# A change to a kernel

A Trainium2 kernel in raw Bass. Each change is traced through the code before it is run; then its result is given, and at the end why.

## The inputs

From the reference program:

~~~python
kernel_name = 'mk_sandwich_d1_jaxref_r4_3895c6'
_drawn_inputs = setup_inputs
def setup_inputs(seed: int=0):
    np.random.seed(seed)
    _w = jnp.asarray
    def _L0_attn_setup():
        import jax, jax.numpy as jnp
        import numpy as np
        import math
        B, S, D = (4, 512, 256)
        H = 16
        HD = D // H
        DL = 64
        LAMBDA_DECAY = 0.01
        key = jax.random.key(seed)
        ks = jax.random.split(key, 8)
        sc = lambda fan_in: 1.0 / math.sqrt(fan_in)
        return {'x': jax.random.normal(ks[0], (B, S, D), dtype=jnp.float32), 'W_q': jax.random.normal(ks[1], (D, D), dtype=jnp.float32) * sc(D), 'W_k': jax.random.normal(ks[2], (D, D), dtype=jnp.float32) * sc(D), 'W_v': jax.random.normal(ks[3], (D, D), dtype=jnp.float32) * sc(D), 'W_o': jax.random.normal(ks[4], (D, D), dtype=jnp.float32) * sc(D), 'W_down_kv': jax.random.normal(ks[5], (D, DL), dtype=jnp.float32) * sc(D), 'W_up_k': jax.random.normal(ks[6], (DL, D), dtype=jnp.float32) * sc(DL), 'W_up_v': jax.random.normal(ks[7], (DL, D), dtype=jnp.float32) * sc(DL)}
    _L0_attn_in = _L0_attn_setup()
    def _L0_ffn_setup():
        import jax, jax.numpy as jnp
        import numpy as np
        HIDDEN = 256
        N_ROUTED = 16
        N_SHARED = 2
        TOP_K = 2
        MID_R = HIDDEN // 4
        MID_S = HIDDEN // 2
        key = jax.random.key(seed)
        ks = jax.random.split(key, 8)
        s = 0.02
        return {'x': jax.random.normal(ks[0], (2, 256, HIDDEN), dtype=jnp.float32), 'router_w': jax.random.normal(ks[1], (HIDDEN, N_ROUTED), dtype=jnp.float32) * s, 'wg_r': jax.random.normal(ks[2], (N_ROUTED, HIDDEN, MID_R), dtype=jnp.float32) * s, 'wu_r': jax.random.normal(ks[3], (N_ROUTED, HIDDEN, MID_R), dtype=jnp.float32) * s, 'wd_r': jax.random.normal(ks[4], (N_ROUTED, MID_R, HIDDEN), dtype=jnp.float32) * s, 'wg_s': jax.random.normal(ks[5], (N_SHARED, HIDDEN, MID_S), dtype=jnp.float32) * s, 'wu_s': jax.random.normal(ks[6], (N_SHARED, HIDDEN, MID_S), dtype=jnp.float32) * s, 'wd_s': jax.random.normal(ks[7], (N_SHARED, MID_S, HIDDEN), dtype=jnp.float32) * s}
    _L0_ffn_in = _L0_ffn_setup()
    _d = {'L0_attn_x': _L0_attn_in['x'], 'L0_attn_W_q': _L0_attn_in['W_q'], 'L0_attn_W_k': _L0_attn_in['W_k'], 'L0_attn_W_v': _L0_attn_in['W_v'], 'L0_attn_W_o': _L0_attn_in['W_o'], 'L0_attn_W_down_kv': _L0_attn_in['W_down_kv'], 'L0_attn_W_up_k': _L0_attn_in['W_up_k'], 'L0_attn_W_up_v': _L0_attn_in['W_up_v'], 'L0_ffn_router_w': _L0_ffn_in['router_w'], 'L0_ffn_wg_r': _L0_ffn_in['wg_r'], 'L0_ffn_wu_r': _L0_ffn_in['wu_r'], 'L0_ffn_wd_r': _L0_ffn_in['wd_r'], 'L0_ffn_wg_s': _L0_ffn_in['wg_s'], 'L0_ffn_wu_s': _L0_ffn_in['wu_s'], 'L0_ffn_wd_s': _L0_ffn_in['wd_s']}
    _x0 = _d['L0_attn_x']
    _d['L0_attn_x'] = jax.random.normal(jax.random.fold_in(jax.random.key(seed), 1), (2, 2048, 256), dtype=_x0.dtype)
    del _x0
    return _d
def setup_inputs(seed=0):
    import zlib
    import numpy as np
    out = dict(_drawn_inputs(seed))
    spreads = {}
    factors = {}
    for name, (base, spread) in spreads.items():
        noise = np.random.default_rng([zlib.crc32(name.encode()), seed]).standard_normal(out[name].shape)
        drawn = base * np.exp(spread * noise) if base else spread * noise
        out[name] = jnp.asarray(drawn.astype(out[name].dtype))
    for name, factor in factors.items():
        out[name] = (out[name] * factor).astype(out[name].dtype)
    return out
~~~

## The kernel

This version passes the check below. Parts that the changes do not touch are left out, as marked.

~~~python
import numpy as np
import concourse.bass as bass
from concourse import mybir
from contextlib import ExitStack
F32 = mybir.dt.float32
U32 = mybir.dt.uint32
I32 = mybir.dt.int32
BF16 = mybir.dt.bfloat16
F32R = mybir.dt.float32r
ALU = mybir.AluOpType
ACT = mybir.ActivationFunctionType
AX = mybir.AxisListType
P = 128
B, S, D = 2, 2048, 256
T = B * S
H, HD = 16, 16
# ... lines 17 to 20 left out
KT = S // P
CH = 512
QC = S // CH
CT = CH // P
NB = T // CH
NE, MR = 16, 64
# ... lines 27 to 29 left out
LN_EPS = 1e-5
# ... lines 31 to 39 left out
ROWS_X = NE * S
FLAGS = 936
def aligned(at):
    return (at + 31) // 32 * 32
def emit(nc, io):
    ctx = ExitStack()
    with ctx:
# ... lines 47 to 52 left out
        small = sb("small", [P, 2096])
# ... lines 54 to 60 left out
        part = sb("part", [P, 2, 2, 3, CH], BF16)
        work_at = aligned(nc.sbuf_base)
        work = sb("work", [P, 17408])
        K_st = nc.alloc_sbuf_tensor_at("K_st", [P, 2, 2, S], F32R, offset=stack_at)
        Q_st = nc.alloc_sbuf_tensor_at("Q_st", [P, 2, 2, S // 2], F32R, offset=work_at + 4 * 3 * S)
        ps = ctx.enter_context(nc.psum_tensor("ps", [P, 8, CH], F32))
        dram = lambda n, s: nc.dram_tensor(n, s, F32, kind="Internal").ap()
        attn_dram = dram("attn_dram", [T, D])
        halves_dram = nc.dram_tensor("halves_dram", [4, B * H, HD, 2, S], F32, kind="Internal").ap()
        xs_dram = [dram(f"xs_dram{b}", [ROWS_X, D]) for b in range(B)]
        y_dram = [dram(f"y_dram{b}", [NT * P, D]) for b in range(B)]
        parts_dram = nc.dram_tensor("parts_dram", [4, 3, B * H, HD, S], BF16, kind="Internal").ap()
        common = dict(nc=nc, io=io, sem=sem, ident=ident, xT=xT, V_all=V_all, decay=decay, small=small,
# ... lines 74 to 82 stand in the diff
            nc.all_engine_barrier()
            common["sem"] = lambda n: nc.alloc_semaphore("s_" + n)
            prologue_shifted(**common)
            layer(**common, attend=attention_shifted)
def carve(t, at, *shape):
    n = int(np.prod(shape))
    v = t[:, at:at + n]
    names = "abcd"[:len(shape)]
    if len(shape) > 1:
        v = v.rearrange(f"p ({' '.join(names)}) -> p {' '.join(names)}", **{k: s for k, s in zip(names[1:], shape[1:])})
    return v
def diagonal_masks(small):
    return carve(small, 1840, P), carve(small, 1968, P)
def chunk_at(c):
    return slice(c * CH, (c + 1) * CH) if isinstance(c, int) else bass.ds(c * CH, CH)
# ... lines 98 to 101 left out
def load_stack(sp, stack, parts_dram, m, par, done):
    for kind in range(4):
        src = parts_dram[kind].rearrange("i h d s -> i (h d) s")[:, bass.ds(m * HD, HD)]
        for pt, row, count in ((0, 0, 3), (1, 3, 2), (2, 5, 1)):
            parts = src[pt:pt + 1].to_broadcast([count, HD, S]) if kind < 2 else src[0:count]
            sp.dma_start(stack[row * HD:(row + count) * HD, par, kind, :], parts).then_inc(done, 16)
def store_halves(sp, halves_dram, part, rows, c, which, done):
    at = (c % 2) * (S // 2) + (c // 2) * CH if which == 0 else c * CH
    cols = slice(at, at + CH) if isinstance(at, int) else bass.ds(at, CH)
# ... lines 111 to 138 left out
def prologue(nc, io, sem, ident, xT, V_all, decay, small, w_qk, w_unit, K_st, Q_st, work, ps, halves_dram, **_):
# ... lines 140 to 151 left out
    bn = carve(small, 0, NB, CT, 6)
    mv = carve(small, 192, NB, CT, 2)
    ve = carve(small, 256, NB, CT)
    rs = carve(small, 288, NB, CT)
    mhalf = carve(small, 320, CT)
    neg_mean = carve(small, 324, NB, CT)
    shift = carve(small, 356, NB, CT)
# ... lines 159 to 163 left out
    late_keys = [sem(f"p_late_keys{c}") for c in range(QC)]
# ... lines 165 to 168 left out
    stats, aggr, var_eps, rstd, xn_ready = sem("stats"), sem("aggr"), sem("var_eps"), sem("rstd"), sem("xn_ready")
# ... lines 170 to 175 left out
    with nc.Block() as block:
        @block.sync
        def _(sp):
# ... lines 179 to 192 left out
            for mask, dst in enumerate(diagonal_masks(small)):
                sp.dma_start(dst, io["c_diag"][mask]).then_inc(dec_in, 16)
            for n in range(4, NB):
                load_block(n)
            for k in range(2 * QC):
                sp.wait_ge(prep_sb, k + 1)
                c, which = divmod(k, 2)
                store_halves(sp, halves_dram, part, slice(0, P), c, which, parts_out[which])
# ... lines 201 to 211 left out
        def _(pool):
            nc.gpsimd.memset(mhalf, -0.5).then_inc(half_set, 1)
# ... lines 214 to 218 left out
            for n in range(NB):
                pool.wait_ge(var_eps, n + 1)
                nc.gpsimd.tensor_tensor(rs[:, n], ve[:, n], mhalf, ALU.pow).then_inc(shift_c, 1)
                pool.wait_ge(shift_c, n + 1)
                nc.gpsimd.tensor_tensor(shift[:, n], neg_mean[:, n], rs[:, n], ALU.mult).then_inc(rstd, 1)
# ... lines 224 to 228 left out
            for k in range(NB - 3, 2 * QC):
                low_parts(k)
            pool.wait_ge(xn_ready, NB)
# ... lines 232 to 236 left out
        def _(dve):
# ... lines 238 to 255 left out
            nc.vector.tensor_tensor(w_kv, w_k, w_v, ALU.add).then_inc(kv_sum, 1)
            nc.vector.tensor_copy(w_qk[:, 0], w_q)
            for n in range(NB):
# ... lines 259 to 261 left out
                i.then_inc(stats, 1)
                dve.wait_ge(stats, n + 1)
                for j in range(CT):
                    i = nc.vector.bn_aggr(mv[:, n, j], bn[:, n, j])
                i.then_inc(aggr, 1)
                dve.wait_ge(aggr, n + 1)
                nc.vector.tensor_scalar(neg_mean[:, n], mv[:, n, :, 0], -1.0, None, ALU.mult)
                nc.vector.tensor_scalar(ve[:, n], mv[:, n, :, 1], LN_EPS, None, ALU.add).then_inc(var_eps, 1)
# ... lines 270 to 277 left out
            for k in range(NB - 3, 2 * QC):
                prepare(k)
        @block.tensor
        def _(pe):
# ... lines 282 to 305 left out
            for n in range(NB):
# ... lines 307 to 309 left out
                for j in range(CT):
                    if j % 2 == 0 and n >= 1:
                        pe.wait_ge(v_sb, 2 * (n - 1) + j // 2 + 1)
                    if j == 2 and n < NB - 1:
# ... lines 314 to 331 left out
        def _(act):
# ... lines 333 to 336 left out
            def normalise(n):
                act.wait_ge(rstd, n + 1)
# ... lines 339 to 356 left out
            for n in range(NB):
                values(n, 0)
                if n < NB - 1:
                    turned(n + 1)
                if n < NB - 2:
# ... lines 362 to 364 left out
            for a in range(2):
                load_first_keys(act, K_st, halves_dram, 1, a, late_keys[1])
    return late_keys
def attention(nc, sem, ident, xT, V_all, decay, small, w_qk, w_unit, K_st, Q_st, work, ps, attn_dram, halves_dram, first_block, late_keys, **_):
# ... lines 369 to 374 left out
    dmask, _ = diagonal_masks(small)
# ... lines 376 to 380 left out
    flags = carve(small, FLAGS, B * H // 2 + 1).bitcast(I32)
# ... lines 382 to 396 left out
    chunk = lambda c: slice(c * CH, (c + 1) * CH)
# ... lines 398 to 419 left out
        at = s * P % HALF
# ... lines 421 to 429 left out
    with nc.Block() as block:
        @block.sync
        def _(sp):
# ... lines 433 to 436 left out
            def pair(it, prep, first, last):
                for par in range(2):
# ... lines 439 to 444 left out
                    if not end:
                        wait(sp, "sc_ps", n * NHALF)
                        if not first or par:
# ... lines 448 to 450 left out
                    if par == 0 and not first:
# ... lines 452 to 461 left out
            for c in range(2, QC):
                for a in range(2):
                    load_first_keys(sp, K_st, halves_dram, c, a, late_keys[c])
# ... lines 465 to 469 left out
        def _(pool):
# ... lines 471 to 477 left out
            def pair(it, prep, first, last):
# ... lines 479 to 494 left out
        def _(dve):
# ... lines 496 to 530 left out
            def set_flag():
# ... lines 532 to 534 left out
                nc.vector.tensor_scalar(flags[:, 0:1], bound_new[:, 0:1], SAFE, None, ALU.is_gt).then_inc(flag, 1)
            def pair(it, prep, first, last):
                for par in range(2):
                    n = it * 2 + par
                    idle = ACC + 1 - par
                    for s in range(NSTEP):
                        mask(n, s)
                        if s == 2 and not (first and par == 0):
                            copy_sums(n - 1, 1 - par)
                        if s == 5 and not (first and par == 0):
# ... lines 545 to 563 left out
        def _(pe):
# ... lines 565 to 571 left out
            def scores(par, n, s, half):
                wait(pe, "exp_done", halves_done(n, s, half))
                for q0, w, a in score_pieces(s, half):
                    c = q0 // CH
                    tile = slice(c % 2 * TILE_ROWS, (c % 2 + 1) * TILE_ROWS)
# ... lines 577 to 591 left out
            def pair(it, prep, first, last):
                for par in range(2):
# ... lines 594 to 597 left out
                    if not (first and par == 0):
                        wait(pe, "stk" + str(par), (it + par) * (16 * HALVES_DMAS))
                    for s in range(NSTEP):
                        if first and par == 0 and s and s % CT == 0:
                            pe.wait_ge(late_keys[s // CT], 16 * 8)
# ... lines 603 to 605 left out
                        elif not (first and par == 0):
                            products(1 - par, n - 1, NSTEP - 2 + s)
                        scores(par, n, s, 1)
                        if s == 4 and not (first and par == 0):
                            transposes(n - 1, 1 - par)
                        if par == 0 and prep:
                            at = ((it // PPU + 1) // KD) * S + (it % PPU) * CH
                            if s == 7:
                                wait(pe, "w", it + 1)
                                if not first:
# ... lines 616 to 635 left out
        def _(act):
            first_block["scalar_start"](act)
            prime(act, "exp_done")
            def pair(it, prep, first, last):
# ... lines 640 to 664 left out
def prologue_shifted(nc, io, sem, ident, xT, V_all, decay, small, w_qk, w_unit, stack, part, work, ps, parts_dram, **_):
# ... lines 666 to 677 left out
    bn = carve(small, 0, NB, CT, 6)
    mv = carve(small, 192, NB, CT, 2)
    ve = carve(small, 256, NB, CT)
    rs = carve(small, 288, NB, CT)
    mhalf = carve(small, 320, CT)
    neg_mean = carve(small, 324, NB, CT)
# ... lines 684 to 691 left out
    stats, aggr, var_eps, rstd, xn_ready = sem("stats"), sem("aggr"), sem("var_eps"), sem("rstd"), sem("xn_ready")
# ... lines 693 to 698 left out
    with nc.Block() as block:
        @block.sync
        def _(sp):
# ... lines 702 to 730 left out
        def _(pool):
            nc.gpsimd.memset(mhalf, -0.5).then_inc(half_set, 1)
            pool.wait_ge(half_set, 1)
            for n in range(NB):
                pool.wait_ge(var_eps, n + 1)
                nc.gpsimd.tensor_tensor(rs[:, n], ve[:, n], mhalf, ALU.pow).then_inc(shift_c, 1)
                pool.wait_ge(shift_c, n + 1)
                nc.gpsimd.tensor_tensor(shift[:, n], neg_mean[:, n], rs[:, n], ALU.mult).then_inc(rstd, 1)
# ... lines 739 to 741 left out
                if n >= NB - 4:
                    if n == NB - 4:
                        pool.wait_ge(w_set, 1)
                    pool.wait_ge(rstd, n + 1)
# ... lines 746 to 748 left out
                    pool.wait_ge(rows_set, n - (NB - 4) + 1)
        @block.vector
        def _(dve):
# ... lines 752 to 775 left out
            nc.vector.tensor_tensor(w_kv, w_k, w_v, ALU.add).then_inc(kv_sum, 1)
            nc.vector.tensor_copy(w_qk[:, 0], w_q)
            for n in range(NB):
# ... lines 779 to 781 left out
                i.then_inc(stats, 1)
                dve.wait_ge(stats, n + 1)
# ... lines 784 to 788 left out
                nc.vector.tensor_scalar(ve[:, n], mv[:, n, :, 1], LN_EPS, None, ALU.add).then_inc(var_eps, 1)
# ... lines 790 to 800 left out
        def _(pe):
# ... lines 802 to 825 left out
            for n in range(NB):
# ... lines 827 to 829 left out
                for j in range(CT):
                    if j % 2 == 0 and n >= 1:
                        pe.wait_ge(v_sb, 2 * (n - 1) + j // 2 + 1)
                    if j == 2 and n < NB - 1:
# ... lines 834 to 851 left out
        def _(act):
# ... lines 853 to 856 left out
            def normalise(n):
                act.wait_ge(rstd, n + 1)
# ... lines 859 to 864 left out
            for n in range(NB):
                if n < NB - 1:
# ... lines 867 to 876 left out
def attention_shifted(nc, sem, ident, xT, V_all, decay, small, w_qk, w_unit, stack, part, work, ps, attn_dram, parts_dram, first_block, **_):
# ... lines 878 to 895 left out
    flags = carve(small, FLAGS, B * H // 2 + 1).bitcast(I32)
# ... lines 897 to 912 left out
    chunk = lambda c: slice(c * CH, (c + 1) * CH)
    def guarded(eng, slot, body, counts):
        eng.wait_ge(mneg_set, 1)
        wait(eng, "flag", slot + 1)
        flag = eng.value_load(flags[0:1, slot:slot + 1] if isinstance(slot, int) else flags[0:1, bass.ds(slot, 1)], min_val=0, max_val=1)
        with eng.If(flag == 1):
            body()
        with eng.Else():
            for name, count in counts.items():
                eng.sem_inc(s_[name], count)
# ... lines 923 to 949 left out
    with nc.Block() as block:
        @block.sync
        def _(sp):
# ... lines 953 to 963 left out
            def pair(it, prep, first, last):
                for par in range(2):
                    n = it * 2 + par
                    end = last and par
                    if not end:
                        wait(sp, "sc_ps", n * NHALF)
                        if not first:
# ... lines 971 to 973 left out
                    if par == 0 and not first:
# ... lines 975 to 995 left out
        def _(pool):
# ... lines 997 to 1013 left out
            def place_diagonal(n, par, kt):
# ... lines 1015 to 1017 left out
                at = slice(kt * P, (kt + 1) * P)
# ... lines 1019 to 1021 left out
            def pair(it, prep, first, last):
# ... lines 1023 to 1038 left out
        def _(dve):
            first_block["vector_start"](dve)
            prime(dve, *"proj_free prep_link prep_sb o_sb rden_sb att_sb d_sb mx_mul mx_red mx_all mx_neg mx_link mx_part z_add bd bd_link flag".split())
            def prepare(c, which, k, bank):
                at = slice(c * CH, (c + 1) * CH) if isinstance(c, int) else bass.ds(c * CH, CH)
# ... lines 1044 to 1059 left out
            def set_flag(slot):
# ... lines 1061 to 1063 left out
                at = flags[:, slot:slot + 1] if isinstance(slot, int) else flags[:, bass.ds(slot, 1)]
# ... lines 1065 to 1085 left out
            def maxima(m, par, bank):
# ... lines 1087 to 1111 left out
                for c in range(QC):
                    wait(dve, "z_ps", m * QC + c + 1)
                    nc.vector.tensor_tensor(diag_s[:, par, chunk(c)], diag_s[:, par, chunk(c)], ps[:, bank], ALU.add).then_inc(s_["z_add"], 1)
# ... lines 1115 to 1121 left out
            def pair(it, prep, first, last):
                for par in range(2):
                    n = it * 2 + par
                    idle = ACC + 1 - par
                    if not (first and par == 0):
# ... lines 1127 to 1142 left out
        def _(pe):
# ... lines 1144 to 1203 left out
            def pair(it, prep, first, last):
                for par in range(2):
# ... lines 1206 to 1209 left out
                    for s in range(NSTEP):
# ... lines 1211 to 1213 left out
                        elif not (first and par == 0):
                            products(1 - par, n - 1, NSTEP - 2 + s)
                        scores(par, n, s, 1)
                        if s == 2 and not (first and par == 0):
                            transposes(n - 1, 1 - par)
                        if par == 0 and prep:
                            at = ((it // PPU + 1) // KD) * S + (it % PPU) * CH
                            if s == 4:
                                wait(pe, "w", it + 1)
                                if not first:
# ... lines 1224 to 1228 left out
                        if s >= NSTEP - QC - 1 and s < NSTEP - 1 and not end:
# ... lines 1230 to 1232 left out
                            else:
# ... lines 1234 to 1236 left out
                                elif not (first and par == 0):
# ... lines 1238 to 1252 left out
        def _(act):
            first_block["scalar_start"](act)
            prime(act, "exp_done", "dexp")
            def pair(it, prep, first, last):
# ... lines 1257 to 1280 left out
def layer(nc, io, sem, ident, xT, V_all, decay, small, w_qk, w_unit, stack, part, work, ps, attn_dram, xs_dram, y_dram, attend, **rest):
# ... lines 1282 to 1290 left out
    halves = lambda at, count: free[:, at:at + count].bitcast(BF16)
# ... lines 1292 to 1313 left out
    zs = carve(work, 0, B * KT, D)
# ... lines 1315 to 1328 left out
    AFTER_ATT = 1088
    bn = [carve(small, AFTER_ATT + 24 * i, CT, 6) for i in range(3)]
    mv = [carve(small, AFTER_ATT + 72 + 8 * i, CT, 2) for i in range(3)]
    var = [carve(small, AFTER_ATT + 96 + 4 * i, CT) for i in range(3)]
    rstd = [carve(small, AFTER_ATT + 108 + 4 * i, CT) for i in range(3)]
    mhalf, neg_mean, shift2 = carve(small, AFTER_ATT + 120, CT), carve(small, AFTER_ATT + 124, CT), carve(small, AFTER_ATT + 128, CT)
    neg_mean3, shift3 = carve(small, AFTER_ATT + 132, CT), carve(small, AFTER_ATT + 136, CT)
# ... lines 1336 to 1354 left out
    first_sb, sum_sb, ve3, rs3, sh3, zn_sb, res_sb = (sem("f_" + n) for n in ("first_sb", "sum_sb", "ve3", "rs3", "sh3", "zn_sb", "res_sb"))
    out_done = [sem(f"out_done{i}") for i in range(2)]
    def need(eng, s, v):
        if v > 0:
            eng.wait_ge(s, v)
# ... lines 1360 to 1363 left out
    tiles_at = lambda n: slice(n * CT, (n + 1) * CT)
    x1_of = lambda r: x1b if r == 0 else x1[:, tiles_at(r), :]
    PARTS = [(n, 0, CT) for n in range(NB - 1)] + [(NB - 1, 0, CT // 2), (NB - 1, CT // 2, CT // 2)]
    tiles_of_part = lambda q: [PARTS[q][0] * CT + PARTS[q][1] + j for j in range(PARTS[q][2])]
    NP = NT // 2
    ORDER = [("T1", 1), ("LA", 2), ("EX", 0), ("KX", 0), ("Y", 1), ("TP", 0, 0), ("TP", 0, 1), ("RK", 0), ("U", 0, 0), ("PL", 0), ("CA", 0),
             ("S1", 1), ("SC", 0, 0), ("U", 0, 1), ("N1", 1, 0), ("N1", 1, 1), ("LX", 2), ("H", 0, 0), ("S2", 1), ("H", 0, 1), ("N2", 1), ("SC", 0, 1)]
    for r in (1, 2):
        ORDER += [("T1", r + 1), ("LA", r + 2), ("D", r - 1, 0), ("Y", r + 1), ("Z", r - 1, 0), ("T2", r), ("D", r - 1, 1), ("SC", r - 1, 2), ("S1", r + 1),
                  ("SC", r - 1, 3), ("LG", r), ("Z", r - 1, 1), ("N1", r + 1, 0), ("N1", r + 1, 1), ("LX", r + 2), ("U", r, 0), ("EX", r), ("U", r, 1), ("S2", r + 1),
                  ("TP", r, 0), ("TP", r, 1), ("H", r, 0), ("RK", r), ("H", r, 1), ("N2", r + 1), ("PL", r), ("CA", r), ("SC", r, 0), ("SC", r, 1)]
    ORDER += [("D", 2, 0), ("SC", 2, 2), ("T2", 3), ("Z", 2, 0), ("T1", 4), ("LA", 5), ("LG", 3), ("Y", 4), ("EX", 3), ("D", 2, 1), ("S1", 4), ("SC", 2, 3), ("Z", 2, 1),
              ("TP", 3, 0), ("TP", 3, 1), ("N1", 4, 0), ("U", 3, 0), ("RK", 3), ("N1", 4, 1), ("LX", 5), ("PL", 3), ("S2", 4), ("SC", 3, 0), ("N2", 4)]
    ORDER += [("T1", 5), ("LA", 6), ("TB", 0, 0), ("TB", 0, 1), ("T2", 4), ("SC", 3, 1), ("H", 3, 0), ("Y", 5), ("LG", 4), ("SC", 3, 2), ("S1", 5), ("SC", 3, 3), ("U", 3, 1),
              ("TB", 0, 2), ("TB", 0, 3), ("EX", 4), ("N1", 5, 0), ("N1", 5, 1), ("LX", 6), ("H", 3, 1), ("FE", 0), ("TP", 4, 0), ("D", 3, 0), ("Z", 3, 0), ("D", 3, 1),
              ("S2", 5), ("TP", 4, 1), ("Z", 3, 1), ("RK", 4), ("N2", 5), ("PL", 4), ("CA", 4), ("SC", 4, 0), ("SC", 4, 1)]
    for r, i in ((5, -1), (6, 5)):
        ORDER += [("T1", r + 1), ("LA", r + 2), ("P", 0, i), ("T2", r), ("FR", 0, 2 * r - 10), ("P", 0, i + 1), ("LG", r), ("Y", r + 1), ("EX", r), ("FR", 0, 2 * r - 9),
                  ("P", 0, i + 2), ("SC", r - 1, 2), ("S1", r + 1), ("SC", r - 1, 3), ("P", 0, i + 3), ("TP", r, 0), ("N1", r + 1, 0), ("P", 0, i + 4),
                  ("N1", r + 1, 1), ("LX", r + 2), ("TP", r, 1), ("RK", r), ("S2", r + 1), ("P", 0, i + 5), ("PL", r), ("CA", r), ("N2", r + 1), ("SC", r, 0), ("SC", r, 1)]
    ORDER += [("SC", 6, 2), ("SC", 6, 3), ("P", 0, 11), ("T2", 7), ("P", 0, 12), ("LG", 7), ("EX", 7), ("P", 0, 13), ("TP", 7, 0), ("P", 0, 14), ("TP", 7, 1), ("RK", 7), ("P", 0, 15), ("PL", 7)]
    ORDER += [("SC", 7, j) for j in range(CT)]
    ORDER += [("P", 0, 16), ("TB", 1, 0), ("P", 0, 17), ("TB", 1, 1), ("P", 0, 18), ("TB", 1, 2), ("P", 0, 19), ("TB", 1, 3), ("P", 0, 20), ("FR", 1, 0), ("P", 0, 21),
# ... lines 1387 to 1391 left out
    for n, i in enumerate((7, 12, 17, 22)):
# ... lines 1393 to 1395 left out
            behind[i + k].append(("SM", n, k))
        behind[i + 4] += [("ST", n, 0)]
        behind[i + 5] += [("ST", n, 1), ("F3", n)]
        behind[i + 7].append(("N3", n, 0))
        behind[i + 8].append(("N3", n, 1))
        behind[i + 9].append(("AD", n))
    for i in range(-1, NP + 2):
        ORDER += [("P", 1, i)] + behind[i]
    gathers = lambda n: [("GA", n, j) for j in range(CT)]
    sums = lambda q: [("SM", q, k) for k in range(4)]
    stats = lambda q: [("ST", q, 0), ("ST", q, 1)]
    norm = lambda q: [("N3", q, 0), ("N3", q, 1)]
    last = behind[NP + 2] + behind[NP + 3]
    ORDER += gathers(4) + [("U", 5, 0)] + last + [("H", 5, 0), ("U", 5, 1)] + gathers(5) + norm(3) + [("H", 5, 1), ("U", 6, 0), ("AD", 3), ("D", 5, 0), ("D", 5, 1), ("Z", 5, 0), ("Z", 5, 1), ("U", 6, 1)]
# ... lines 1410 to 1416 stand in the diff
        sequence += [(n, u) for u in uses.get(what, ())]
    turn = {ru: i for i, ru in enumerate(sequence)}
    PAIRED = turn[(6, T1)]
    def up_banks(r, h):
        if h == 0 or r == 4:
            return SG, SU
        return (GU[0], DOWN[0]) if r < 4 else GU
    def down_banks(r):
        return (SG, SU) if r <= 4 else (TR, R) if r == 6 else DOWN
    def copies(i):
        return sum(u < LG for _, u in sequence[:i])
    def copied(eng, r, use):
        eng.wait_ge(r_cp, copies(turn[(r, use)] + 1))
    def taken(eng, i):
        need(eng, r_cp, copies(i))
        need(eng, r_dv, i - copies(i))
# ... lines 1433 to 1436 left out
    def load_attention(sp, m):
        need(sp, r_ps, turn[(m - 1, T1 + 1)] + 1 if m else 0)
# ... lines 1439 to 1441 left out
    def load_x(sp, m):
        need(sp, x1_sb, m)
# ... lines 1444 to 1491 left out
    def copy_out(act, r, use):
# ... lines 1493 to 1499 left out
        elif use < T2:
            if use == Y:
                need(act, x1_sb, r)
# ... lines 1503 to 1507 left out
    def second_norm(act, r):
# ... lines 1509 to 1514 left out
        for j in range(CT):
            i_ = nc.scalar.activation(xn[r % 2][:, j], x1_of(r)[:, j], ACT.Identity, bias=shift2[:, j:j + 1], scale=rstd[1][:, j:j + 1])
        i_.then_inc(xn_sb, 1)
# ... lines 1518 to 1523 left out
    def first_factors(pool, r):
        pool.wait_ge(ve1, r + 1)
        nc.gpsimd.tensor_tensor(rstd[0], var[0], mhalf, ALU.pow).then_inc(rs1, 1)
    def second_factors(pool, r):
        pool.wait_ge(ve2, r + 1)
        need(pool, xn_sb, r)
        nc.gpsimd.tensor_tensor(rstd[1], var[1], mhalf, ALU.pow).then_inc(rs2, 1)
        pool.wait_ge(rs2, r + 1)
        nc.gpsimd.tensor_tensor(shift2, neg_mean, rstd[1], ALU.mult).then_inc(sh2, 1)
    linked = [0]
    def link(dve, ins):
        linked[0] += 1
        ins.then_inc(r_link, 1)
        dve.wait_ge(r_link, linked[0])
    def statistics(dve, i, src):
        for j in range(CT):
            i_ = nc.vector.bn_stats(bn[i][:, j], src(j))
        link(dve, i_)
        nc.vector.memset(var[i], LN_EPS)
        for j in range(CT):
            i_ = nc.vector.bn_aggr(mv[i][:, j], bn[i][:, j])
        link(dve, i_)
    def first_statistics(dve, r):
        copied(dve, r, Y + 1)
        statistics(dve, 0, lambda j: y[:, j])
        nc.vector.tensor_tensor(var[0], var[0], mv[0][:, :, 1], ALU.add).then_inc(ve1, 1)
    def first_norm(dve, r):
        dve.wait_ge(rs1, r + 1)
        for j in range(CT):
            i_ = nc.vector.tensor_scalar(y[:, j], y[:, j], mv[0][:, j, 0:1], rstd[0][:, j:j + 1], ALU.subtract, ALU.mult)
        i_.then_inc(yn_sb, 1)
    def first_sum(dve, r):
        dve.wait_ge(yn_sb, r + 1)
        dve.wait_ge(xr_in, r * 16 + 16)
        nc.vector.tensor_tensor(x1_of(r), y, x_in, ALU.add).then_inc(x1_sb, 1)
    def second_statistics(dve, r):
        dve.wait_ge(x1_sb, r + 1)
        need(dve, sh2, r)
        statistics(dve, 1, lambda j: x1_of(r)[:, j])
        nc.vector.tensor_scalar(neg_mean, mv[1][:, :, 0], -1.0, None, ALU.mult)
        nc.vector.tensor_tensor(var[1], var[1], mv[1][:, :, 1], ALU.add).then_inc(ve2, 1)
    def bc(v, w):
        return v.unsqueeze(2).to_broadcast([P, CT, w])
    def logits_less_max(dve, r):
# ... lines 1568 to 1570 left out
        need(dve, ex_sb, r)
# ... lines 1572 to 1574 left out
    def top_picks(dve, r):
        dve.wait_ge(ex_sb, r + 1)
        nc.vector.tensor_reduce(zsum, ex, AX.X, ALU.add)
        for j in range(CT):
            i_ = nc.vector.max(top[:, j], ex[:, j])
        link(dve, i_)
        nc.vector.scalar_tensor_tensor(den, zsum, TOP_EPS, top[:, :, 0], ALU.mult, ALU.add)
        for j in range(CT):
            i_ = nc.vector.max_index(idx[:, j], top[:, j], ex[:, j])
        i_.then_inc(idx_sb, 1)
    def top_weights(dve, r):
        dve.wait_ge(idx_sb, r + 1)
        nc.vector.tensor_copy(idxf, idx)
        link(dve, nc.vector.tensor_tensor(den, den, top[:, :, 1], ALU.add))
# ... lines 1589 to 1592 left out
        need(dve, r_ps, turn[(r - 2, RK)] + 1 if r >= 2 else 0)
        nc.vector.tensor_tensor(both[:, r % 2], picks[:, tiles_at(r), 0], picks[:, tiles_at(r), 1], ALU.add).then_inc(both_sb, 1)
    def carry_on(dve, r):
# ... lines 1596 to 1598 left out
        need(dve, r_ps, turn[(r - 1, RK)] + 1 if r else 0)
        link(dve, nc.vector.tensor_reduce(load_of, both[:, r % 2].rearrange("p j e -> p e j"), AX.X, ALU.add))
        if r % 4:
            link(dve, nc.vector.tensor_tensor(carry[:, (r + 1) % 2], load_of, carry[:, r % 2], ALU.add))
        else:
            link(dve, nc.vector.tensor_copy(carry[:, (r + 1) % 2], load_of))
    def place(dve, r):
# ... lines 1606 to 1609 left out
        link(dve, nc.vector.tensor_tensor(ranks, bank[:, 0:CT * NE].rearrange("p (j e) -> p j e", j=CT),
                                          e_rows.unsqueeze(1).to_broadcast([P, CT, NE]), ALU.add))
        dve.sem_inc(r_dv, 1)
        link(dve, nc.vector.tensor_tensor(picked, picks[:, tiles_at(r)], ranks.unsqueeze(2).to_broadcast([P, CT, 2, NE]), ALU.mult))
        link(dve, nc.vector.tensor_reduce(row_at[:, tiles_at(r)], picked, AX.X, ALU.add))
# ... lines 1615 to 1619 left out
    def tiles_by_expert(dve):
        link(dve, nc.vector.tensor_tensor(square, load_of.unsqueeze(2).to_broadcast([P, NE, NE]), k_rows.unsqueeze(1).to_broadcast([P, NE, NE]), ALU.is_gt))
        link(dve, nc.vector.tensor_reduce(tiles_of, square, AX.X, ALU.add))
        link(dve, nc.vector.tensor_tensor(square, tiles_of.unsqueeze(1).to_broadcast([P, NE, NE]), upto, ALU.mult))
        link(dve, nc.vector.tensor_reduce(last_of, square, AX.X, ALU.add))
        link(dve, nc.vector.tensor_scalar(over_of, load_of, -float(P), 0.0, ALU.add, ALU.max))
        link(dve, nc.vector.tensor_tensor(more_of[:, 0:NE - 1], over_of[:, 1:], over_of[:, 0:NE - 1], ALU.subtract))
    def experts_of_tiles(dve):
        link(dve, nc.vector.tensor_tensor(seen, row(last_of), one(tile_no).unsqueeze(2).to_broadcast([1, NT, NE - 1]), ALU.is_le))
        link(dve, nc.vector.tensor_reduce(one(tile_e), seen, AX.X, ALU.add))
    def places_of_tiles(dve):
        link(dve, nc.vector.tensor_tensor(weighed, seen, row(tiles_of), ALU.mult))
        link(dve, nc.vector.tensor_reduce(one(tile_0), weighed, AX.X, ALU.add))
    def rows_of_tiles(dve, b):
        link(dve, nc.vector.tensor_tensor(weighed, seen, row(more_of), ALU.mult))
        link(dve, nc.vector.tensor_reduce(one(tile_r), weighed, AX.X, ALU.add))
        nc.vector.tensor_scalar(one(tile_r), one(tile_r), one(over_of)[:, 0:1], None, ALU.add)
# ... lines 1637 to 1639 left out
        nc.vector.scalar_tensor_tensor(one(rows_tab)[:, b], one(tile_e), float(S), one(tile_r), ALU.mult, ALU.add).then_inc(tab_sb, 1)
# ... lines 1641 to 1643 left out
    tokens = lambda b: slice(b * KT, (b + 1) * KT)
    def gaps_of_tokens(dve, b):
        at = tokens(b)
# ... lines 1647 to 1650 left out
        link(dve, nc.vector.tensor_reduce(gap, wide_, AX.X, ALU.add))
        dve.wait_ge(put_sb, 4 * b + 4)
        link(dve, nc.vector.tensor_tensor(gap, gap, row_at[:, at], ALU.add))
    def overlaps(dve):
        link(dve, nc.vector.tensor_scalar(more_of, tiles_of, float(P), -float(P), ALU.mult, ALU.add))
        link(dve, nc.vector.tensor_tensor(shift_of, more_of, over_of, ALU.subtract))
        link(dve, nc.vector.tensor_tensor(more_of, more_of, e_rows, ALU.add))
        link(dve, nc.vector.tensor_scalar(shift_of, shift_of, 0.0, None, ALU.max))
    def tokens_in_last(dve, b):
        at = tokens(b)
        link(dve, nc.vector.tensor_tensor(wide_, picks[:, at], every(more_of), ALU.mult))
        link(dve, nc.vector.tensor_reduce(last, wide_, AX.X, ALU.add))
        link(dve, nc.vector.tensor_tensor(last, row_at[:, at], last, ALU.is_ge))
    def rows_of_tokens(dve, b):
        at = tokens(b)
        link(dve, nc.vector.tensor_tensor(wide_, picks[:, at], every(shift_of), ALU.mult))
        link(dve, nc.vector.tensor_reduce(over, wide_, AX.X, ALU.add))
        link(dve, nc.vector.tensor_tensor(last, last, over, ALU.mult))
        nc.vector.tensor_tensor(get_at[:, at], gap, last, ALU.add).then_inc(get_sb, 1)
    def sync_first(sp):
# ... lines 1671 to 1678 left out
        for i, name in enumerate(("L0_ffn_wg_s", "L0_ffn_wu_s")):
# ... lines 1680 to 1683 left out
    def sync_weights(sp, half):
        if half == 0:
            for i, name in enumerate(("L0_ffn_wg_r", "L0_ffn_wu_r")):
# ... lines 1687 to 1696 left out
    def gpsimd_start(pool):
        nc.gpsimd.memset(mhalf, -0.5).then_inc(pool_set, 1)
# ... lines 1699 to 1736 left out
    att_stored = attend(nc=nc, io=io, sem=sem, ident=ident, xT=xT, V_all=V_all, decay=decay, small=small, w_qk=w_qk, w_unit=w_unit,
                        stack=stack, part=part, work=work, ps=ps, attn_dram=attn_dram, first_block=first_block, **rest)
    IN_TABLE = "experts are sums of NE - 1 comparisons, rows are bounded by their expert's last tile"
# ... lines 1740 to 1742 left out
    with nc.Block() as block:
        @block.sync
        def _(sp):
            rows = {}
            def load_rows(b, i):
                _, values = nc.values_load_multi_w_load_instructions(rows_tab[0:1, b, 2 * i:2 * i + 4], engines=[mybir.EngineType.SP], min_val=0, max_val=ROWS_X - P,
                                                                     skip_runtime_bounds_check_because=IN_TABLE)
                rows[0], rows[1] = values[0:2], values[2:4]
            def fetch(b, i):
# ... lines 1752 to 1760 left out
                need(sp, tr_ps, g - 2)
# ... lines 1762 to 1771 left out
            def store(q):
                n, first, count = PARTS[q]
                sp.wait_ge(res_sb, q + 1)
                sp.dma_start(out_dram[:, n, first:first + count], res[q % 2][:, 0:count]).then_inc(out_done[q % 2], 16)
            for what, n, *at in ORDER:
                if what == "LA" and n < NB:
                    load_attention(sp, n)
                elif what == "LX" and n < NB:
# ... lines 1780 to 1787 left out
                elif what == "AD":
                    store(n)
            for par in range(2):
                sp.wait_ge(out_done[par], 16 * len(PARTS[par::2]))
        @block.gpsimd
        def _(pool):
# ... lines 1794 to 1805 left out
                    nc.gpsimd.indirect_dma_start(xs_dram[r // 4], bass.IndirectOffsetOnAxis(ap=at, axis=0), xn[r % 2][:, j], None).then_inc(put_done[r % 2][i], 16)
            def fetched(n, j, i):
                return yg_last[i] if n == PARTS[-1][0] and j >= PARTS[-1][1] else yg_in[n % 2][i]
            def gather(n, j):
                b = n // 4
                if n % 4 == 0 and j == 0:
                    pool.wait_ge(get_sb, b + 1)
                    for par in range(2):
                        pool.wait_ge(y_out[par], 16 * NP // 2 * (b + 1))
                if j == 0:
                    need(pool, sum_sb, 2 * (n - 1))
                for i in range(2):
                    if n < 4:
                        few_calls(yg_in, n * CT + j - 1, i)
# ... lines 1820 to 1831 stand in the diff
                elif what == "S2":
                    second_factors(pool, n)
                elif what == "SC":
                    scatter(n, at[0])
                elif what == "GA":
                    gather(n, at[0])
                elif what == "F3":
                    third_factors(n)
        @block.scalar
        def _(act):
            experts = {}
            def silu(r, h):
                if r == 0 and h == 0:
                    act.wait_ge(*att_stored)
                act.wait_ge(sg_ps, 2 * r + h + 1)
                need(act, hid_sb, 2 * (r - 1) + h + 1 if r else 0)
                nc.scalar.activation(gate_s[h], ps[:, up_banks(r, h)[0]], ACT.Silu).then_inc(silu_sb, 1)
            def keep_sums(r, half):
                act.wait_ge(sd_ps, 2 * r + half + 1)
                dst = zs[:, r * CT + 2 * half:r * CT + 2 * half + 2]
                nc.scalar.copy(dst, ps[:, down_banks(r)[half]].rearrange("p (j d) -> p j d", j=2)).then_inc(zs_sb, 1)
            def slot(b, i):
                if 0 <= i < NP:
                    g = pair_no(b, i)
                    act.wait_ge(gu_ps, g + 1)
                    need(act, hr_sb, g - 1)
# ... lines 1858 to 1862 left out
                    if i % 2 == 0:
                        _, values = nc.values_load_multi_w_load_instructions(exp_tab[0:1, b, 2 * i:2 * i + 4], engines=[mybir.EngineType.Activation], min_val=0,
                                                                             max_val=(NE - 1) * 2 * MR, skip_runtime_bounds_check_because=IN_TABLE)
                        experts[i], experts[i + 1] = values[1], values[3]
                    need(act, dn_ps, g - 1)
                    nc.scalar.copy(w_b[MR:P, g % 2], w_dr[MR:P, bass.ds(experts[i] * 2, D)]).then_inc(wb_sb, 1)
                if 0 <= i - 2 < NP:
                    g = pair_no(b, i - 2)
                    act.wait_ge(dn_ps, g + 1)
                    need(act, y_out[g % 2], 16 * (g // 2))
                    nc.scalar.copy(y_sb[:, g % 2], ps[:, DOWN[0]:DOWN[1] + 1, 0:D]).then_inc(y_done, 1)
            def third_norm(q, half):
                tiles = tiles_of_part(q)
                if half == 0:
                    act.wait_ge(sh3, q + 1)
                for j in range(half * len(tiles) // 2, (half + 1) * len(tiles) // 2):
                    t = tiles[j]
                    i_ = nc.scalar.activation(zs[:, t], zs[:, t], ACT.Identity, bias=shift3[:, j:j + 1], scale=rstd[2][:, j:j + 1])
                if half:
                    i_.then_inc(zn_sb, 1)
            for what, n, *at in ORDER:
# ... lines 1884 to 1901 left out
        def _(pe):
            experts = {}
            def up(r, h):
                g_bank, u_bank = up_banks(r, h)
                x = lambda k: xT[:, k, chunk_at(r)]
                if h == 0:
                    if r <= 5:
                        need(pe, zs_sb, 2 * r)
# ... lines 1910 to 1917 left out
                else:
                    need(pe, hid_sb, 2 * r)
# ... lines 1920 to 1939 left out
            def turn_rows(b, i):
# ... lines 1941 to 1944 left out
                need(pe, tr_sb, g)
# ... lines 1946 to 1950 left out
            def load_experts(b, i):
                if 0 <= i < NP and i % 2 == 0:
                    _, values = nc.values_load_multi_w_load_instructions(exp_tab[0:1, b, 2 * i:2 * i + 4], engines=[mybir.EngineType.PE], min_val=0,
                                                                         max_val=(NE - 1) * 2 * MR, skip_runtime_bounds_check_because=IN_TABLE)
                    experts[i], experts[i + 1] = values[0:2], values[2:4]
            def gates_and_ups(b, i):
# ... lines 1957 to 1960 left out
                need(pe, hT_sb, g - 1)
# ... lines 1962 to 1973 left out
            def downs(b, i):
# ... lines 1975 to 1979 left out
                need(pe, y_done, g)
# ... lines 1981 to 1992 left out
            for what, n, *at in ORDER:
# ... lines 1994 to 2003 left out
        def _(dve):
            def hidden(r, h):
                dve.wait_ge(su_ps, 2 * r + h + 1)
                dve.wait_ge(silu_sb, 2 * r + h + 1)
                need(dve, sd_ps, 2 * r)
                nc.vector.tensor_tensor(hid_s[:, h], gate_s[h], ps[:, up_banks(r, h)[1]], ALU.mult).then_inc(hid_sb, 1)
            def slot(b, i):
                if 0 <= i + 1 < NP:
                    g = pair_no(b, i + 1)
                    dve.wait_ge(tr_ps, g + 1)
                    need(dve, gu_ps, g - 1)
                    nc.vector.tensor_copy(xsT[:, g % 2].rearrange("p k a t -> p (k a t)"), ps[:, TR]).then_inc(tr_sb, 1)
                if 0 <= i - 1 < NP:
                    g = pair_no(b, i - 1)
                    dve.wait_ge(hT_ps, g + 1)
                    need(dve, dn_ps, g - 1)
                    nc.vector.tensor_copy(hT[:, g % 2], ps[:, GU[g % 2], 2 * P:3 * P]).then_inc(hT_sb, 1)
                if 0 <= i < NP:
                    g = pair_no(b, i)
                    dve.wait_ge(gate_sb, g + 1)
                    need(dve, hT_ps, g - 1)
                    ups = ps[:, GU[g % 2], 0:2 * P].rearrange("p (a i m) -> p a i m", a=2, i=2)[:, :, 1]
                    nc.vector.tensor_tensor(hid_r[:, g % 2], gate_r[:, g % 2], ups, ALU.mult).then_inc(hr_sb, 1)
            def add_result(q, i, half):
                n, first, count = PARTS[q]
                tiles = tiles_of_part(q)
                if i == 0 and half == 0:
                    for choice in range(2):
                        if first:
                            dve.wait_ge(yg_last[choice], 16 * count)
                        else:
                            dve.wait_ge(yg_in[n % 2][choice], 16 * (CT * (n // 2) + count))
                    dve.wait_ge(zs_sb, 2 * n + 2)
                if i:
                    dve.wait_ge(first_sb, 2 * q + half + 1)
                for t in tiles[half * count // 2:(half + 1) * count // 2]:
                    i_ = nc.vector.scalar_tensor_tensor(zs[:, t], yg[n % 2][:, t % CT, i], wts[:, t, i:i + 1], zs[:, t], ALU.mult, ALU.add)
# ... lines 2041 to 2064 stand in the diff
                nc.vector.tensor_tensor(res[q % 2][:, 0:count], zs[:, at], x1[:, at, :], ALU.add).then_inc(res_sb, 1)
            for what, n, *at in ORDER:
                if what == "S1":
                    first_statistics(dve, n)
                elif what == "N1":
                    if at[0] == 0:
                        first_norm(dve, n)
                    else:
                        first_sum(dve, n)
                elif what == "S2":
                    second_statistics(dve, n)
                elif what == "EX":
                    logits_less_max(dve, n)
                elif what == "TP":
# ... lines 2079 to 2115 left out
                elif what == "AD":
# ... lines 2117 to 2132 left out
def kernel(**inputs):
# ... lines 2134 to 2139 left out
    for name, a in [(n, _np.ascontiguousarray(inputs[n])) for n in _INS] + list(constants().items()):
        arrays[f"in_{name}"] = a
        io[name] = nc.dram_tensor(f"in_{name}", a.shape, _mybir.dt.from_np(a.dtype), kind="ExternalInput").ap()
    io["out"] = nc.dram_tensor("out_0", (B, S, D), _mybir.dt.float32, kind="ExternalOutput").ap()
# ... lines 2144 to 2146 left out
~~~

## The check

Each version is built for the chip and then run in the instruction-level simulator with its race detector on. The run must end, and the outputs must be finite and agree with the reference within bounds. A version can fail by a data race, a semaphore race, a deadlock, NaN or inf, wrong values, a read of memory that it has not written, or a refusal by the build. The simulator fills memory that was never written with NaN and refuses most reads of bytes that still belong to an earlier tile.

## Change 1, to the kernel above

~~~diff
--- before.py
+++ after.py
@@ -74,9 +74,9 @@
                       w_qk=w_qk, w_unit=w_unit, stack=stack, part=part, work=work, ps=ps,
                       attn_dram=attn_dram, parts_dram=parts_dram, xs_dram=xs_dram, y_dram=y_dram, halves_dram=halves_dram, K_st=K_st, Q_st=Q_st)
         late_keys = prologue(**common)
-        layer(**common, attend=attention, late_keys=late_keys)
         flags = small[:, FLAGS:FLAGS + B * H // 2 + 1].bitcast(I32)
         beyond = nc.values_load(flags[0:1, 0:1], min_val=0, max_val=1)
+        layer(**common, attend=attention, late_keys=late_keys)
         with nc.If(beyond == 1):
             nc.all_engine_barrier()
             nc.clear_and_free_semaphores(given)
@@ -1410,7 +1410,7 @@
     ORDER += sums(4) + [("H", 6, 0)] + stats(4) + [("F3", 4)] + gathers(6) + [("U", 7, 0), ("H", 6, 1), ("D", 6, 0)] + norm(4) + [("D", 6, 1), ("Z", 6, 0), ("Z", 6, 1), ("U", 7, 1)]
     ORDER += sums(5) + [("H", 7, 0), ("AD", 4)] + stats(5) + [("F3", 5)] + gathers(7) + [("H", 7, 1), ("D", 7, 0), ("D", 7, 1)] + norm(5) + [("Z", 7, 0), ("Z", 7, 1)]
     ORDER += sums(6) + [("AD", 5)] + stats(6) + [("F3", 6)] + norm(6)
-    ORDER += sums(7) + stats(7) + [("F3", 7), ("AD", 6)] + norm(7) + sums(8) + stats(8) + [("F3", 8), ("AD", 7)] + norm(8) + [("AD", 8)]
+    ORDER += sums(7) + stats(7) + [("F3", 7), ("AD", 6)] + sums(8) + stats(8) + [("F3", 8), ("AD", 7), ("AD", 8)]
     uses = {"T1": (T1, T1 + 1), "Y": (Y, Y + 1), "T2": (T2, T2 + 1), "LG": (LG,), "RK": (RK,)}
     sequence = [(0, u) for u in range(RK)]
     for what, n, *_ in ORDER:
@@ -1820,12 +1820,14 @@
                     at = get_at[:, n * CT + j, i:i + 1]
                     nc.gpsimd.indirect_dma_start(yg[n % 2][:, j, i], None, y_dram[b], bass.IndirectOffsetOnAxis(ap=at, axis=0)).then_inc(fetched(n, j, i), 16)
             def third_factors(q):
-                _, _, count = PARTS[q]
+                _, first, count = PARTS[q]
+                at = slice(first, first + count)
                 pool.wait_ge(ve3, q + 1)
-                need(pool, zn_sb, q)
-                nc.gpsimd.tensor_tensor(rstd[2][:, 0:count], var[2][:, 0:count], mhalf[:, 0:count], ALU.pow).then_inc(rs3, 1)
-                pool.wait_ge(rs3, q + 1)
-                nc.gpsimd.tensor_tensor(shift3[:, 0:count], neg_mean3[:, 0:count], rstd[2][:, 0:count], ALU.mult).then_inc(sh3, 1)
+                need(pool, zn_sb, min(q, NB - 1))
+                nc.gpsimd.tensor_tensor(rstd[2][:, at], var[2][:, at], mhalf[:, at], ALU.pow).then_inc(rs3, 1)
+                if q < NB - 1:
+                    pool.wait_ge(rs3, q + 1)
+                    nc.gpsimd.tensor_tensor(shift3[:, at], neg_mean3[:, at], rstd[2][:, at], ALU.mult).then_inc(sh3, 1)
             for what, n, *at in ORDER:
                 if what == "S1":
                     first_factors(pool, n)
@@ -2041,24 +2043,33 @@
                 i_.then_inc(sum_sb if i else first_sb, 1)
             def third_sums(q):
                 dve.wait_ge(sum_sb, 2 * q + 2)
-                need(dve, sh3, q)
+                need(dve, sh3, min(q, NB - 1))
+                need(dve, rs3, q)
                 for j, t in enumerate(tiles_of_part(q)):
                     i_ = nc.vector.bn_stats(bn[2][:, j], zs[:, t])
                 i_.then_inc(bn3_sb, 1)
             def third_statistics(q):
-                _, _, count = PARTS[q]
+                _, first, count = PARTS[q]
+                at = slice(first, first + count)
                 dve.wait_ge(bn3_sb, q + 1)
-                nc.vector.memset(var[2], LN_EPS)
+                nc.vector.memset(var[2][:, at], LN_EPS)
                 for j in range(count):
                     i_ = nc.vector.bn_aggr(mv[2][:, j], bn[2][:, j])
                 link(dve, i_)
-                nc.vector.tensor_scalar(neg_mean3[:, 0:count], mv[2][:, 0:count, 0], -1.0, None, ALU.mult)
-                nc.vector.tensor_tensor(var[2][:, 0:count], var[2][:, 0:count], mv[2][:, 0:count, 1], ALU.add).then_inc(ve3, 1)
+                nc.vector.tensor_scalar(neg_mean3[:, at], mv[2][:, 0:count, 0], -1.0, None, ALU.mult)
+                nc.vector.tensor_tensor(var[2][:, at], var[2][:, at], mv[2][:, 0:count, 1], ALU.add).then_inc(ve3, 1)
             def result(q):
                 n, _, count = PARTS[q]
                 tiles = tiles_of_part(q)
                 at = slice(tiles[0], tiles[0] + count)
-                dve.wait_ge(zn_sb, q + 1)
+                if q < NB - 1:
+                    dve.wait_ge(zn_sb, q + 1)
+                else:
+                    dve.wait_ge(rs3, q + 1)
+                    for j, t in enumerate(tiles):
+                        factor = PARTS[q][1] + j
+                        i_ = nc.vector.tensor_scalar(zs[:, t], zs[:, t], neg_mean3[:, factor:factor + 1], rstd[2][:, factor:factor + 1], ALU.add, ALU.mult)
+                    link(dve, i_)
                 if n == 0:
                     dve.wait_ge(x1_kept, 1)
                 need(dve, out_done[q % 2], 16 * (q // 2))
~~~

### Trace

1. The diff, hunk by hunk.
- Hunk 1: moves `flags = small[:, FLAGS:FLAGS + B * H // 2 + 1].bitcast(I32)` and `beyond = nc.values_load(flags[0:1, 0:1], min_val=0, max_val=1)` from after `layer(..., attend=attention, ...)` to before it. Touches `small` column 936 and the condition of `nc.If(beyond == 1)`.
- Hunk 2: drops `norm(7)` and `norm(8)` from `ORDER`. Touches ScalarE `third_norm`, `zn_sb`, `sh3`, `zs`.
- Hunk 3: `third_factors` uses columns `first:first+count` of `rstd[2]`, `var[2]`, `mhalf`, `shift3`, `neg_mean3`; caps the `zn_sb` wait at 7; skips `shift3` and `sh3` for q = 7, 8.
- Hunk 4: `third_sums` caps the `sh3` wait at 7 and adds a wait on `rs3`; `third_statistics` slices `var[2]` and `neg_mean3`; `result` normalises `zs` on VectorE for q = 7, 8 after `rs3`.

2. Constants. T = 4096, CH = 512, so NB = 8 and CT = 4. `PARTS` holds (0,0,4) to (6,0,4), then q = 7 as (7,0,2) and q = 8 as (7,2,2). Tiles of q = 7 are 28, 29; of q = 8 are 30, 31. `q < NB - 1` holds for q = 0 to 6. `flags` spans 2·16/2 + 1 = 17 columns, 936 to 952.

3. Hunk 1, the writer of the bytes read. The load reads partition 0, column 936 of `small`. The printed writer is in `attention`: `nc.vector.tensor_scalar(flags[:, 0:1], bound_new[:, 0:1], SAFE, None, ALU.is_gt).then_inc(flag, 1)`. `attention` is called only from `layer`, through `att_stored = attend(...)`. In the passing order the load came after `layer`, so after `set_flag`. Now it comes after `prologue` and before `layer`.

4. Does `prologue` write column 936? Its printed carves of `small`: `bn` 0 to 191 (8·4·6), `mv` 192 to 255, `ve` 256 to 287, `rs` 288 to 319, `mhalf` 320 to 323, `neg_mean` 324 to 355, `shift` 356 to 387, and the masks at 1840 to 1967 and 1968 to 2095. None covers 936. No printed line of `prologue` names `FLAGS` or `flags`; the name is carved only in `emit`, `attention` and `attention_shifted`. Lines 159 to 163 of `prologue` are left out. On the printed lines the moved load is the first access to these bytes.

5. What follows from that read. The load stands in each loading engine's stream ahead of that engine's part of `layer`. The writer `set_flag` sits deep in VectorE's attention block, behind semaphore-gated work. The load carries no wait on `flag`, which the shifted path's `guarded` does have: `wait(eng, "flag", slot + 1)` before `eng.value_load(flags...)`. Unwritten memory holds NaN in the simulator; bitcast to I32, that pattern is neither 0 nor 1, so it breaks the declared `min_val=0, max_val=1`. This load has no `skip_runtime_bounds_check_because`, unlike the loads of `rows_tab` and `exp_tab`. The read of unwritten bytes occurs right after the prologue, before any instruction of hunks 2 to 4. If the load itself were let through, `beyond == 1` would be false and the fallback skipped. A race against the later `set_flag` write, if there were one, would be seen only once the write runs, later than the read.

6. Hunk 2, what leaves with `norm(7)` and `norm(8)`: the waits `act.wait_ge(sh3, 8)` and `(sh3, 9)`, the increments of `zn_sb` to 8 and 9, and the ScalarE rewrites of `zs` tiles 28 to 31. `zn_sb` now ends at 7, `sh3` at 7, `rs3` at 9, `ve3` at 9. Is any printed wait beyond those totals? `need(pool, zn_sb, min(q, 7))` peaks at 7; `need(dve, sh3, min(q, 7))` at 7; `dve.wait_ge(zn_sb, q + 1)` runs only to q = 6, value 7; `act.wait_ge(sh3, q + 1)` only to 7; `dve.wait_ge(rs3, q + 1)` reaches 9. All are reachable.

7. Cycle check over the tail. VectorE order: ST(7,0), ST(7,1), AD 6, SM 8, ST(8,0), ST(8,1), AD 7, AD 8. Pool order: F3 7, F3 8. ST(7,0) needs `sh3` ≥ 7 and `rs3` ≥ 7, both from F3 6. F3 7 needs `ve3` ≥ 8 from ST(7,1) and `zn_sb` ≥ 7 from `norm(6)`, which needs only `sh3` ≥ 7. ST(8,0) needs `rs3` ≥ 8 from F3 7. F3 8 needs `ve3` ≥ 9 from ST(8,1). AD 7 and AD 8 need `rs3` ≥ 8 and ≥ 9. Every wait points backwards, so no deadlock arises here.

8. Hunk 3, buffer reuse on Pool. For q = 0 and q = 3, `first` = 0 and `at` = 0:4, as before. F3 7 writes `rstd[2][:, 0:2]`, last read by `norm(6)` on ScalarE and by Pool's `shift3` product for q = 6. `zn_sb` ≥ 7 follows `norm(6)`, which followed `sh3` ≥ 7, so both readers are done. F3 8 writes `rstd[2][:, 2:4]`; AD 7 reads columns 0 and 1, which are disjoint. `mhalf[:, 2:4]` lies inside the CT = 4 columns set by `gpsimd_start`. All operands are SBUF, legal for GpSimd.

9. Hunk 4, `var[2]` and `neg_mean3`. ST(7,1) overwrites columns 0:2; Pool's q = 6 readers are closed by `need(dve, sh3, 7)`. ST(8,1) writes columns 2:4, disjoint from F3 7's read of `var[2][:, 0:2]`, and `need(dve, rs3, 8)` orders it as well. The `memset` precedes the linked `bn_aggr`, in the same place as before, and the add comes after `link`. `mv[2][:, 0:2]` is rewritten by ST(8,1) after `rs3` ≥ 8, which follows `ve3` = 8, the completion of its last reader in ST(7,1).

10. Hunk 4, the new normalisation. For q = 7, `factor` = 0, 1 on tiles 28, 29; for q = 8, `factor` = 2, 3 on tiles 30, 31. These match the columns written in step 9. The value is (z + neg_mean)·rstd, the same as ScalarE's rstd·z + neg_mean·rstd. Both pointer scalars are fp32 and SBUF, as VectorE requires one dtype for the pair. The Trainium skill, "VectorE: DVE Perf Modes", warns that a `[P,1]` scalar read right after its same-engine write is stale without a semaphore. Here `neg_mean3` is written just before the instruction that raises `ve3`, and the reader waits on `rs3`, which follows `ve3`. The `bn_stats` read of `zs` is finished by `bn3_sb`. `link(dve, i_)` guards the final add into `res`.

11. Weighing. Hunks 2 to 4 close on counts, ordering and values. Hunk 1 reads `small` column 936 before its only printed writer, at a point ahead of all of `layer`. That read of unwritten bytes comes first on every schedule, above the possible race report with `set_flag`. The forecast is a failure by a read of memory that was never written.

Verdict before the run: it reads memory that it has not written, or goes out of bounds (chance of passing: 10 in 100).

### Result

The version read memory that it had not written, or went out of bounds.

~~~text
RuntimeError: Attempt to read data for sbuf tensor small (id: 7) accessed memory that's uninitialized
~~~

## Trying a fix

Steps 3 to 5 found this fault: the uninitialized `small` in the message fits hunk 1's load of column 936 ahead of `layer`, whose `set_flag` writes it. The message prints no column. A repair can put `beyond` behind `layer`; only that line's place is wrong.

~~~diff
--- before.py
+++ after.py
@@ -76,6 +76,6 @@
         late_keys = prologue(**common)
         flags = small[:, FLAGS:FLAGS + B * H // 2 + 1].bitcast(I32)
+        layer(**common, attend=attention, late_keys=late_keys)
         beyond = nc.values_load(flags[0:1, 0:1], min_val=0, max_val=1)
-        layer(**common, attend=attention, late_keys=late_keys)
         with nc.If(beyond == 1):
             nc.all_engine_barrier()
~~~

The load again follows `layer` and so `set_flag`, as in the passing kernel. The early stop hid hunks 2 to 4. There `zn_sb` and `sh3` end at 7 and `rs3` at 9, which covers every printed wait. In AD 7 the wait for `rs3` of 8 may see 9, but the ninth increment follows the eighth on Pool. Left-out users of `zn_sb` are the remaining risk. Chance of passing: 88 in 100.

The patched version passed the check.

The pass confirms that the place of the load was the fault and that hunks 2 to 4 hold together in the simulator; the patched version was not run on a chip, and no run tested those hunks one by one. The patch cures the fault by letting the writer run first. It gives up hunk 1's early load, of which only the early `flags` view remains.

## Why change 1 failed

The rule comes from the message: the simulator refuses a load like this one of bytes that nothing has written. Before the change, the load stood behind the whole of `layer` in each loading engine's stream. Waits there on later VectorE increments, such as `sp.wait_ge(res_sb, q + 1)`, put it behind the write of the flag.

A chip would be harmed too, by the code: `nc.If(beyond == 1)` would branch on leftover SBUF bytes rather than on the comparison with `SAFE`, so `attention_shifted` could be skipped for inputs that need it. The output for these inputs on a chip is not run.

The trace in hindsight. Steps 3 and 4 decided it, and both hold. Step 4 rested on left-out lines of `prologue`; the message and the patched pass, from two versions that differ only in the load's place, show that they leave the bytes of this load unwritten. Step 5's account of a NaN pattern breaking `min_val=0, max_val=1` was a guess about a later check: the message reports the read itself, and neither the range check nor the race with `set_flag` showed in a run.

To carry over. When a read, such as a `values_load` of a flag, is moved earlier, find the instruction that writes those bytes and confirm that a wait or a barrier still orders the read after that write has completed. Between engines, a later place in the emit order alone is not enough.
